# A change to a kernel

A Trainium2 kernel in raw Bass. Each change is traced through the code before it is run; then its result is given, and at the end why.

## The inputs

From the reference program:

~~~python
kernel_name = 'mk_sandwich_d2_jaxref_r8_bc1ee3'
~~~

The reference program's inputs, by name, type and shape:

~~~text
L0_attn_x: float32 [16, 256, 128]
L0_attn_Wq: float32 [128, 128]
L0_attn_Wk1: float32 [128, 128]
L0_attn_Wk2: float32 [128, 128]
L0_attn_Wv: float32 [128, 128]
L0_attn_Wo: float32 [128, 128]
L0_attn_lambda_logit: float32 [16]
L0_ffn_wqkv: float32 [2, 128, 1536]
L0_ffn_q_scale: float32 [2, 64]
L0_ffn_k_scale: float32 [2, 64]
L0_ffn_wo: float32 [2, 512, 128]
L0_ffn_ln_g: float32 [2, 128]
L0_ffn_ln_b: float32 [2, 128]
L0_ffn_w1: float32 [2, 128, 682]
L0_ffn_b1: float32 [2, 682]
L0_ffn_w2: float32 [2, 341, 128]
L0_ffn_b2: float32 [2, 128]
L1_attn_A: float32 [32, 32]
L1_attn_Bm: float32 [32, 32]
L1_attn_C: float32 [128, 32]
L1_attn_D: float32 [128]
L1_attn_W_in: float32 [32, 128]
L1_attn_b_in: float32 [32]
L1_ffn_router_w: float32 [8, 128]
L1_ffn_w_gate: float32 [8, 128, 256]
L1_ffn_w_up: float32 [8, 128, 256]
L1_ffn_w_down: float32 [8, 256, 128]
~~~

## The kernel

This version passes the check below. Parts that the changes do not touch are left out, as marked.

~~~python
import numpy as np
import concourse.bass as bass
from concourse import mybir
from contextlib import ExitStack
FP32 = mybir.dt.float32
BF16 = mybir.dt.bfloat16
ALU = mybir.AluOpType
ACT = mybir.ActivationFunctionType
AX = mybir.AxisListType
P = 128
D = 128
BATCH = 16
# ... lines 13 to 16 left out
class Signal:
    opened = []
    def __init__(self, sem, per, base=0):
        self.sem, self.per, self.base = sem, per, base + 1
        self.opened.append(self)
    def early(self, k):
        return k + 1
    def at(self, pair, half, k):
        return pair * (2 * self.per) + (half * self.per + k + self.base)
class Chain(Signal):
    def __init__(self, sem, per, base=0):
# ... lines 28 to 30 left out
        self.eng, self.pair, self.half, self.k = eng, pair, half, 0
# ... lines 32 to 61 left out
def differential_attention(nc, X, F, consts, weights, load_later, scale_tables):
# ... lines 63 to 68 left out
    with ExitStack() as ctx:
        sb = lambda name, shape, dt=FP32: ctx.enter_context(nc.sbuf_tensor("a_" + name, shape, dt))
        ps = lambda name, shape: ctx.enter_context(nc.psum_tensor("a_" + name, shape, FP32))
        sem = lambda name: lent(nc.alloc_semaphore("a_" + name))
# ... lines 73 to 102 left out
        USES, PRE = 8, 4
        misc_full = Signal(sem("misc_full"), USES, PRE)
        misc_free = Signal(sem("misc_free"), USES, PRE)
# ... lines 106 to 135 left out
        def _(pool):
# ... lines 137 to 157 left out
            pool.wait_ge(misc_free.sem, misc_free.early(2))
# ... lines 159 to 179 left out
        def _(dve):
# ... lines 181 to 226 left out
            def floored(pair, half, t):
                q = (half - 1) % 2
                dve.wait_ge(misc_full.sem, misc_full.at(pair, half, E_OT0 + t + 1))
# ... lines 230 to 264 left out
            dve.wait_ge(rs_ready.sem, rs_ready.early(1))
# ... lines 266 to 268 left out
            for pair in range(LAST):
                for half in range(2):
                    own.begin(dve, pair, half)
                    for s in range(H):
# ... lines 273 to 288 left out
                        if s == 7:
                            dve.wait_ge(rs_ready.sem, rs_ready.at(pair, half, 1))
                            dve.wait_ge(misc_full.sem, misc_full.at(pair, half - 1, P_XNT + 1))
# ... lines 292 to 334 left out
        def _(act):
# ... lines 336 to 352 left out
            def move_ot(pair, half, g):
                act.wait_ge(summed.sem, summed.at(pair, half, GH // 2 * (g + 1)))
                if g == 0:
                    act.wait_ge(misc_full.sem, misc_full.at(pair, half, E_OT1 + 1))
                act.activation(OT[:, g, :], psO[:, :], ACT.Copy).then_inc(otmoved.sem, 1)
            def copy(dst, src, full, scale=1.0):
                act.wait_ge(misc_full.sem, full)
                act.activation(dst, src, ACT.Copy, scale=scale).then_inc(misc_free.sem, 1)
# ... lines 361 to 373 left out
            for n, use in enumerate((P_XNT, P_Q, P_K, P_V)):
                prepare(use, 0, misc_full.early(n + 1))
            exps(0, 0, 0)
            for pair in range(LAST):
                for half in range(2):
                    p = (half + 1) % 2
                    for s in range(H):
                        if s == 7:
                            copy(OnT[:, :], psM[:, 0:T], misc_full.at(pair, half, E_ONT + 1))
                        if s == 9:
                            act.wait_ge(added.sem, added.at(pair, half, 0))
                            copy(y[:, :, :], psM[:, T:512].rearrange("p (t n) -> p t n", t=QT),
                                 misc_full.at(pair, half, E_Y + 1))
                        if 10 <= s <= 13:
# ... lines 388 to 394 left out
                            prepare(use, p, misc_full.at(pair, half, use + 1))
# ... lines 396 to 405 left out
            copy(OnT[:, :], psM[:, 0:T], misc_full.at(LAST, 0, E_ONT + 1))
            act.wait_ge(added.sem, added.at(LAST, 0, 0))
            copy(y[:, :, :], psM[:, T:512].rearrange("p (t n) -> p t n", t=QT), misc_full.at(LAST, 0, E_Y + 1))
            ln.apply(act, LAST - 1, ln.tiles(F, LAST - 1))
        @block.tensor
        def _(pe):
# ... lines 412 to 453 left out
            def use_misc(use, p, free):
# ... lines 455 to 480 left out
                ins.then_inc(misc_full.sem, 1)
            pe.wait_ge(zeroed, 12)
            pe.wait_ge(xn_ready.sem, xn_ready.early(1))
            for n, use in enumerate((P_XNT, P_Q, P_K, P_V)):
                use_misc(use, 0, misc_free.early(n))
            pe.wait_ge(misc_free.sem, misc_free.early(PRE))
# ... lines 487 to 512 left out
class Layernorms:
    G = 4
    def __init__(self, nc, ctx, name, src, minus_half):
        sem = lambda n: lent(nc.alloc_semaphore(name + n))
# ... lines 517 to 557 left out
    def apply_tile(self, act, g, dst, t):
        if t == 0:
            act.wait_ge(self.shift_ready, g + 1)
        return act.activation(dst[:, t, :], self.tiles(self.src, g)[:, t, :], ACT.Identity,
                              bias=self.shift[:, g, t:t + 1], scale=self.rs[:, g, t:t + 1])
def window_attention(nc, name, F, consts, w):
# ... lines 564 to 572 left out
    with ExitStack() as ctx:
        sb = lambda n, shape, dt=FP32: ctx.enter_context(nc.sbuf_tensor(name + n, shape, dt))
        ps = lambda n, shape: ctx.enter_context(nc.psum_tensor(name + n, shape, FP32))
        sem = lambda n: lent(nc.alloc_semaphore(name + n))
# ... lines 577 to 599 left out
        U_TQ0, U_TK0, U_V0, U_TQ1, U_TK1, U_WO, U_V2, U_HT = range(8)
        USES, PRE = 8, 9
        PEELED = ((U_HT, 0), (U_V0, 0), (U_V2, 0), (U_HT, 1), (U_TQ0, 0), (U_TK0, 0), (U_TQ1, 0),
                  (U_TK1, 0), (U_HT, 2))
        bank = lambda use: (PRE + use) % 2
        misc_full = Signal(sem("misc_full"), USES, PRE)
        misc_free = Signal(sem("misc_free"), USES, PRE)
        qk_full = Signal(sem("qk_full"), QT, 2 * QT)
        squared = Signal(sem("squared"), QT, 2 * QT)
        ss_ready = Signal(sem("ss_ready"), QT, 2 * QT)
        rn_ready = Signal(sem("rn_ready"), QT, 2 * QT)
        parts = Signal(sem("parts"), QT, 2 * QT)
        summed = Signal(sem("summed"), QT, 2 * QT)
        qk_ready = Signal(sem("qk_ready"), QT, 2 * QT)
        scored = Signal(sem("scored"), NP)
        maxed = Signal(sem("maxed"), NP)
        exped = Signal(sem("exped"), NP, 2)
        mixed = Signal(sem("mixed"), NP, 2)
        turned = Signal(sem("turned"), NP, 2)
        evaced = Signal(sem("evaced"), NP, 2)
        pved = Signal(sem("pved"), NP, 2)
        otmoved = Signal(sem("otmoved"), NP, 1)
        stage_full = Signal(sem("stage_full"), 1, 3)
        v_moved = [sem("v_moved_even"), sem("v_moved_odd")]
        zeroed = sem("zeroed")
        cleared = sem("cleared")
        own = Chain(sem("own"), CHAIN_B, 4)
        block = ctx.enter_context(nc.Block())
        LAST = BATCH // 2
        def f_of(pair, half):
            return F[:, bass.ds((pair * 2 + (half + 1)) * QT, QT), :]
        @block.sync
        def _(sp):
            open_signals(sp)
            def move_v(p):
                sp.dma_start(v[0:64, p, 1, :], v[64:P, p, 0, :]).then_inc(v_moved[p], 16)
                sp.dma_start(v[64:P, p, 1, :], v[0:64, p, 2, :]).then_inc(v_moved[p], 16)
            sp.wait_ge(cleared, 3)
            sp.wait_ge(misc_free.sem, misc_free.early(3))
            move_v(0)
            for pair in range(LAST):
                for half in range(2):
                    sp.wait_ge(misc_free.sem, misc_free.at(pair, half, U_V2 + 1))
                    move_v(1 - half)
            sp.wait_ge(v_moved[0], 32 * (LAST + 1))
            sp.wait_ge(v_moved[1], 32 * LAST)
        @block.gpsimd
        def _(pool):
            def stage(pair, half):
                pool.tensor_copy(staged[:, :, :], f_of(pair, half)).then_inc(stage_full.sem, 1)
            def root_norms(pair, half, t):
                pool.wait_ge(ss_ready.sem, ss_ready.at(pair, half, t + 1))
                pool.tensor_tensor(rn[:, t, :], ss[:, t, :], minus_half[:, 0:2 * H], ALU.pow).then_inc(rn_ready.sem, 1)
            stage(0, 0)
            for tile in (dT, v, OT):
                pool.memset(tile[:, 1], 0.0).then_inc(cleared, 1)
            pool.wait_ge(misc_full.sem, misc_full.early(1))
            stage(0, 1)
            for t in range(QT):
                root_norms(0, -2, t)
            pool.wait_ge(misc_full.sem, misc_full.early(4))
            stage(0, 2)
            for t in range(QT):
                root_norms(0, -1, t)
            for pair in range(LAST):
                for half in range(2):
                    pool.wait_ge(misc_full.sem, misc_full.at(pair, half - 1, U_HT + 1))
                    stage(pair, half + 3)
                    for t in range(QT):
                        root_norms(pair, half, t)
        @block.vector
        def _(dve):
            src = psQ[:, :].rearrange("p (a h e) -> p a h e", a=2, e=HD)
            out = part[:, :, :].rearrange("p b (a h e) -> p b a h e", a=2, e=HD)
            tab = lambda a, t, lo, n: a[:, t, :, lo:lo + n].unsqueeze(2).broadcast_to([P, 2, H, n])
            def norms(pair, half, t):
                dve.wait_ge(squared.sem, squared.at(pair, half, t + 1))
                dve.wait_ge(rn_ready.sem, rn_ready.at(pair, half, t - 1))
                own.mark(dve.tensor_reduce(ss[:, t, :], sq[:, :].rearrange("p (h e) -> p h e", e=HD),
                                           axis=AX.X, op=ALU.add))
# ... lines 680 to 694 stand in the diff
                    dve.wait_ge(misc_full.sem, used)
                dve.tensor_tensor(qk[:, t, :].rearrange("p (h e) -> p h e", e=HD),
                                  rot[:, :].rearrange("p (h e) -> p h e", e=HD),
                                  rn[:, t, :].unsqueeze(2).broadcast_to([P, 2 * H, HD]), ALU.mult)\
                   .then_inc(qk_ready.sem, 1)
            def maxima(pair, half, g):
                s = g % 2
                dve.wait_ge(scored.sem, scored.at(pair, half, g + 1))
                dve.tensor_reduce(nm[:, s, :], psS[:, s, :].rearrange("p (w k) -> p w k", k=P), axis=AX.X,
                                  op=ALU.max, negate=True).then_inc(maxed.sem, 1)
            def inverse(pair, half, g):
                s = g % 2
                dve.wait_ge(exped.sem, exped.at(pair, half, g + 1))
                return own.mark(dve.reciprocal(rz[:, s, :], Z[:, s, :]))
            def normalise(pair, half, g, k):
                s = g % 2
                dve.wait_ge(turned.sem, turned.at(pair, half, g - 1))
                own.wait(k)
                dve.tensor_tensor(d[:, s], E[:, s], rz[:, s, :].unsqueeze(2).broadcast_to([P, NW, P]), ALU.mult)\
                   .then_inc(mixed.sem, 1)
            def residual(pair, half, full, m):
                dve.wait_ge(misc_full.sem, full)
                fs = f_of(pair, half - 1)
                dve.tensor_tensor(fs, psM[:, m, 0:T].rearrange("p (t n) -> p t n", t=QT), fs, ALU.add)\
                   .then_inc(misc_free.sem, 1)
            dve.memset(hT[:, :, 0:1], 0.0).then_inc(zeroed, 1)
            dve.memset(psO[:, :], 0.0).then_inc(zeroed, 1)
# ... lines 722 to 739 stand in the diff
                for half in range(2):
                    own.begin(dve, pair, half)
                    for s in range(NP):
                        k = inverse(pair, half, s)
# ... lines 744 to 754 stand in the diff
                            residual(pair, half, misc_full.at(pair, half, U_WO + 1), bank(U_WO))
                            rotate(pair, half, 1)
                    own.end()
            residual(LAST, 0, misc_full.at(LAST, 0, 1), bank(0))
        @block.scalar
        def _(act):
            def exps(pair, half, g):
                s = g % 2
                act.wait_ge(maxed.sem, maxed.at(pair, half, g + 1))
                act.wait_ge(mixed.sem, mixed.at(pair, half, g - 1))
                for n in range(NW):
                    ins = act.activation(E[:, s, n, :], psS[:, s, n * P:(n + 1) * P], ACT.Exp, bias=nm[:, s, n:n + 1],
                                         accum_out=Z[:, s, n:n + 1])
                ins.then_inc(exped.sem, 1)
            def evac_d(pair, half, g):
                s = g % 2
                act.wait_ge(turned.sem, turned.at(pair, half, g + 1))
                act.wait_ge(pved.sem, pved.at(pair, half, g - 1))
                act.activation(dT[:, s].rearrange("p w j q -> p (w j q)"), psT[:, :], ACT.Copy)\
                   .then_inc(evaced.sem, 1)
            def move_ot(pair, half, g, p):
                act.wait_ge(pved.sem, pved.at(pair, half, g + 1))
                if g == 0:
                    act.wait_ge(misc_full.sem, misc_full.at(pair, half - 1, U_WO + 1))
                act.activation(OT[:, p, g, :], psO[:, :], ACT.Copy).then_inc(otmoved.sem, 1)
            def square(pair, half, t):
                act.wait_ge(qk_full.sem, qk_full.at(pair, half, t + 1))
                act.wait_ge(ss_ready.sem, ss_ready.at(pair, half, t))
                act.activation(sq[:, :], psQ[:, :], ACT.Square).then_inc(squared.sem, 1)
            def use_copy(use, p, full, m):
                act.wait_ge(misc_full.sem, full)
                if use == U_HT:
                    act.activation(hT[0:64, p, :], psM[0:64, m, 0:T], ACT.Copy)
                    ins = act.activation(hT[64:P, p, 1:T], psM[64:P, m, 0:T - 1], ACT.Copy)
                elif use in (U_V0, U_V2):
                    ins = act.activation(v[:, p, 2 * (use == U_V2), :], psM[:, m, :], ACT.Copy)
                elif use in (U_TQ0, U_TQ1):
                    n = 2 * (use == U_TQ1)
                    for j in range(2):
                        rows = slice(64 * j, 64 * j + 64)
                        ins = act.activation(qm[rows, p, :, n:n + 2, j, :],
                                             psM[rows, m, :].rearrange("p (g w q) -> p g w q", w=2, q=64), ACT.Copy)
                else:
                    c = P * (use == U_TK1)
                    ins = act.activation(kT[:, p, :, c:c + P], psM[:, m, :].rearrange("p (n t) -> p n t", t=P), ACT.Copy)
                ins.then_inc(misc_free.sem, 1)
            act.wait_ge(zeroed, 1)
            for signal, n in ((exped, 2), (mixed, 2), (turned, 2), (evaced, 2), (pved, 1)):
                act.sem_inc(signal.sem, n)
            for n, (use, batch) in enumerate(PEELED):
                if use == U_TQ0:
                    act.wait_ge(zeroed, 3)
                    act.wait_ge(cleared, 3)
                use_copy(use, batch % 2, misc_full.early(n + 1), n % 2)
                if n < 2:
                    square(0, -2, n)
                if use == U_TK0:
                    square(0, -1, 0)
            exps(0, 0, 0)
            square(0, -1, 1)
            for pair in range(LAST):
                for half in range(2):
                    copy = lambda use: use_copy(use, 1 - half, misc_full.at(pair, half, use + 1), bank(use))
                    for s in range(NP):
                        exps(pair, half + (s + 1) // NP, (s + 1) % NP)
                        if s in (0, 2):
                            square(pair, half, s // 2)
                        if s != 2:
                            copy((U_TQ0, U_TQ1, None, U_V2)[s])
                        evac_d(pair, half, s)
                        if s < 2:
                            copy((U_TK0, U_TK1)[s])
                        if s == 3:
                            copy(U_HT)
                        move_ot(pair, half - (s == 0), (s - 1) % NP, 1 - half if s == 0 else half)
                        if s == 0:
                            act.wait_ge(pved.sem, pved.at(pair, half, 0))
                            copy(U_V0)
            move_ot(LAST, -1, NP - 1, 1)
        @block.tensor
        def _(pe):
            def scores(pair, half, g):
                s, p = g % 2, half % 2
                pe.wait_ge(exped.sem, exped.at(pair, half, g - 1))
                pe.matmul(psS[:, s, :], identb[:, :], behind[:, :], start=True, stop=False)
                for n in range(NW):
                    ins = pe.matmul(psS[:, s, n * P:(n + 1) * P], qm[:, p, g, n].rearrange("p j q -> p (j q)"),
                                    kT[:, p, g, KEYS[n]:KEYS[n] + P], start=False, stop=(n == NW - 1))
                ins.then_inc(scored.sem, 1)
            def turn(pair, half, g):
                s = g % 2
                pe.wait_ge(mixed.sem, mixed.at(pair, half, g + 1))
                pe.wait_ge(evaced.sem, evaced.at(pair, half, g))
                for n in range(NW):
                    ins = pe.transpose(psT[:, n * P:(n + 1) * P], d[:, s, n, :], ident[:, :])
                ins.then_inc(turned.sem, 1)
            def outputs(pair, half, g):
                s, p = g % 2, half % 2
                pe.wait_ge(evaced.sem, evaced.at(pair, half, g + 1))
                pe.wait_ge(otmoved.sem, otmoved.at(pair, half, g))
                out = lambda j: psO[64 * j:64 * j + 64, :]
                vh = lambda j, t: v[:, p, t, (2 * g + j) * HD:(2 * g + j + 1) * HD]
                for j in range(2):
                    pe.matmul(out(j)[:, 0:P], vh(j, 0), dT[:, s, 0:2, j, :], start=True, stop=True)
                for j in range(2):
                    pe.matmul(out(j)[:, P:192], vh(j, 1), dT[:, s, 2, j, :], start=True, stop=True)
                for j in range(2):
                    ins = pe.matmul(out(j)[:, 192:T], vh(j, 2), dT[:, s, 3, j, :], start=True, stop=True)
                ins.then_inc(pved.sem, 1)
# ... lines 864 to 869 stand in the diff
                ins.then_inc(qk_full.sem, 1)
            def use_misc(use, free, p, m):
                out = psM[:, m, :]
                pe.wait_ge(misc_free.sem, free)
                if use == U_HT:
                    for t in range(QT):
                        ins = pe.transpose(out[:, t * P:(t + 1) * P], staged[:, t, :], ident[:, :])
                elif use == U_WO:
                    for t in range(QT):
                        for n in range(NP):
                            ins = pe.matmul(out[:, t * P:(t + 1) * P], OT[:, p, n, t * P:(t + 1) * P], wo[:, n, :],
                                            start=(n == 0), stop=(n == NP - 1))
                elif use in (U_V0, U_V2):
                    t = P * (use == U_V2)
                    ins = pe.matmul(out, hT[:, p, t:t + P], wv[:, :], start=True, stop=True)
                else:
                    t, a = int(use in (U_TQ1, U_TK1)), int(use in (U_TK0, U_TK1))
                    for n in range(NP):
                        ins = pe.transpose(out[:, n * P:(n + 1) * P],
                                           qk[:, t, a * W + n * P:a * W + (n + 1) * P], ident[:, :])
                ins.then_inc(misc_full.sem, 1)
            for n, (use, batch) in enumerate(PEELED):
                if n == 1:
                    pe.wait_ge(misc_free.sem, misc_free.early(1))
                    project(0, -2, 0)
                if n == 2:
                    project(0, -2, 1)
                if use == U_HT:
                    pe.wait_ge(stage_full.sem, stage_full.early(1 + batch))
                if use in (U_TQ0, U_TQ1):
                    pe.wait_ge(qk_ready.sem, qk_ready.early(1 + (use == U_TQ1)))
                if n < 2:
                    use_misc(use, misc_free.early(0), 0, n)
                else:
                    use_misc(use, misc_free.early(n - 1), 0, n % 2)
                if use == U_TK0:
                    pe.wait_ge(misc_free.sem, misc_free.early(4))
                    project(0, -1, 0)
            pe.wait_ge(misc_free.sem, misc_free.early(PRE))
            pe.wait_ge(zeroed, 3)
            pe.wait_ge(cleared, 3)
            scores(0, 0, 0)
            scores(0, 0, 1)
            project(0, -1, 1)
            project(0, 0, 0)
            for pair in range(LAST):
                for half in range(2):
                    use = lambda u: use_misc(u, misc_free.at(pair, half, u - 1 + (u in (U_V2, U_HT))), 1 - half,
                                             bank(u))
                    for s in range(NP):
                        if s == 2:
                            pe.wait_ge(misc_free.sem, misc_free.at(pair, half, U_TK1 + 1))
                        scores(pair, half + (s + 2) // NP, (s + 2) % NP)
                        if s < 2:
                            pe.wait_ge(qk_ready.sem, qk_ready.at(pair, half - 1, s + 1))
                        if s != 2:
                            use((U_TQ0, U_TQ1, None, U_V2)[s])
                        turn(pair, half, s)
                        if s == 2:
                            pe.wait_ge(otmoved.sem, otmoved.at(pair, half, 0))
                        if s == 3:
                            pe.wait_ge(stage_full.sem, stage_full.at(pair, half, 1))
                        use((U_TK0, U_TK1, U_WO, U_HT)[s])
                        if s == 1:
                            pe.wait_ge(v_moved[half], pair * 32 + 32)
                        outputs(pair, half - 1 if s == 0 else half, (s - 1) % NP)
                        if s == 0:
                            use(U_V0)
                        if s == 1:
                            project(pair, half, 1)
                        if s == 3:
                            pe.wait_ge(misc_free.sem, misc_free.at(pair, half, U_HT + 1))
                            project(pair, half + 1, 0)
            outputs(LAST, -1, NP - 1)
            pe.wait_ge(otmoved.sem, otmoved.at(LAST, 0, 0))
            use_misc(U_WO, misc_free.at(LAST, 0, 0), 1, bank(0))
def feed_forward(nc, name, F, consts, w, X=None):
    NT = 4
    N = NT * P
    PAIRS = TILES // NT // 2
# ... lines 950 to 954 left out
    with ExitStack() as ctx:
        sb = lambda n, shape, dt=FP32: ctx.enter_context(nc.sbuf_tensor(name + n, shape, dt))
        ps = lambda n, shape: ctx.enter_context(nc.psum_tensor(name + n, shape, FP32))
        sem = lambda n: lent(nc.alloc_semaphore(name + n))
# ... lines 959 to 1105 left out
        def _(act):
            def take_x(full):
                act.wait_ge(x_full.sem, full)
                act.activation(hT[:, :], psX[:, :], ACT.Identity, scale=lg[:, 0:1], bias=lb[:, 0:1])\
# ... lines 1110 to 1116 left out
            take_x(x_full.early(1))
# ... lines 1118 to 1132 left out
        def _(pe):
# ... lines 1134 to 1138 left out
            turn_x(xn_ready.early(1))
# ... lines 1140 to 1171 left out
        sem = lambda n: lent(nc.alloc_semaphore("s_" + n))
# ... lines 1173 to 1254 left out
NE = 8
NT = 4
# ... lines 1257 to 1259 left out
SLOTS = 2 * TILES + NE
# ... lines 1261 to 1264 left out
        self.eng, self.sem, self.n = eng, sem, 0
# ... lines 1266 to 1279 left out
def mixture_of_experts(nc, X, F, out, rows, results, consts, c, w, ws, states, filled, fills):
# ... lines 1281 to 1288 left out
    with ExitStack() as ctx:
        sb = lambda n, shape, dt=FP32: ctx.enter_context(nc.sbuf_tensor("mx_" + n, shape, dt))
        ps = lambda n, shape: ctx.enter_context(nc.psum_tensor("mx_" + n, shape, FP32))
        sem = lambda n: nc.alloc_semaphore("mx_" + n)
# ... lines 1293 to 1303 left out
        both = sb("both", [P, GROUPS, NT, NE])
# ... lines 1305 to 1316 left out
        used = sb("used", [P, SLOTS, NE])
# ... lines 1318 to 1421 left out
        def _(dve):
# ... lines 1423 to 1480 left out
            def tiles_of_experts():
# ... lines 1482 to 1497 left out
                mark(dve.tensor_tensor(used[:, :, :], past[:, :, :],
                                       need[:, :].unsqueeze(1).broadcast_to([P, SLOTS, NE]), ALU.mult))
                last()
                mark(dve.tensor_reduce(begin[:, :], used[:, :, :], axis=AX.X, op=ALU.add))
# ... lines 1502 to 1600 left out
        def _(act):
# ... lines 1602 to 1639 left out
            act.activation(sg[:, :, :], top[:, :, 0:2], ACT.Exp, scale=-1.0).then_inc(expd, 1)
# ... lines 1641 to 1649 left out
            for g in range(GROUPS + 2):
                if g < GROUPS:
                    act.wait_ge(fetched[g], 32)
                    for t in range(NT):
                        ins = act.activation(ln.tiles(F, g)[:, t, :], ln.tiles(F, g)[:, t, :], ACT.Copy,
                                             scale=sg[:, g * NT + t, 0:1])
# ... lines 1656 to 1768 left out
def build(nc, ins, consts_in, out, stop=None):
    with ExitStack() as ctx:
        sb = lambda name, shape, dt=FP32: ctx.enter_context(nc.sbuf_tensor(name, shape, dt))
        sem = lambda name: nc.alloc_semaphore(name)
# ... lines 1773 to 1786 left out
        for k, n, src, at in (("identb", P, "ident", 0), ("causal", P, "causal", 1), ("behind", 4 * P, "behind", 2)):
# ... lines 1788 to 1799 left out
        for l in range(2):
            n = str(l)
            w = {"wqk": sb("wqk" + n, [P, 1024]), "wv": sb("wv" + n, [P, 512]), "wo": sb("wo" + n, [P, 4, D]),
                 "cos": sb("cos" + n, [P, QT, 2, 64]), "sin": sb("sin" + n, [P, QT, 2, 64]),
                 "scale": sb("scale" + n, [P, 2, 64]), "scaler": sb("scaler" + n, [P, 2, 64])}
# ... lines 1805 to 1807 left out
            for a, k in enumerate(("q_scale", "k_scale")):
                s = ins[k][l, :]
                later += [(w["scale"][:, a, :], row(s)), (w["scaler"][:, a, 0:32], row(s[32:64])),
# ... lines 1811 to 1836 left out
        with nc.Block() as block:
# ... lines 1838 to 1859 left out
            def _(act):
                act.wait_ge(loaded, 16 * len(first))
                act.activation(neglam[:, :], neglam[:, :], ACT.Exp, scale=-1.0).then_inc(ready, 1)
# ... lines 1863 to 1894 left out
        def scale_tables(dve):
            dve.wait_ge(loaded_later, 16 * len(later))
            for w in wB:
                for tab, s in (("cos", "scale"), ("sin", "scaler")):
# ... lines 1899 to 1930 left out
def constants():
# ... lines 1932 to 1944 left out
    half = np.arange(0, 64, 2).astype(f)
# ... lines 1946 to 1949 left out
    scale = base[None] ** ((t - f(128)) / f(32))[:, None]
    scale = np.concatenate([scale] * 2, -1)
    sign = np.where(np.arange(64) < 32, -1, 1).astype(f)
    both = lambda a: np.stack([f(8) * a * scale, a / scale], 1)
# ... lines 1954 to 2002 left out
~~~

## The check

Each version is built for the chip and then run in the instruction-level simulator with its race detector on. The run must end, and the outputs must be finite and agree with the reference within bounds. A version can fail by a data race, a semaphore race, a deadlock, NaN or inf, wrong values, a read of memory that it has not written, or a refusal by the build. The simulator fills memory that was never written with NaN and refuses most reads of bytes that still belong to an earlier tile. The race detector takes semaphore waits and drains, with what follows from them, as order. Queue order serves between TensorE's matmuls and transposes, except in the row-tile case below; on another engine it does not order a compute instruction's write after an earlier compute instruction's read, whatever the distance. It also counts as data races, when nothing orders them, two engines on one PSUM bank and 32-partition quadrant, reads included; two matmuls from different row tiles of one tiling mode into one bank and quadrant; and two Pool instructions in which different Q7 cores both read or both write the same 16 partitions, the cores being counted from each operand's start partition. A wait on an engine's compute instruction covers its earlier compute instructions. Most reads of SBUF or PSUM bytes last written under another tensor's name are refused, padding included.

## Change 1, to the kernel above

~~~diff
--- before.py
+++ after.py
@@ -680,15 +680,17 @@
                 own.last()
                 dve.tensor_scalar(ss[:, t, :], ss[:, t, :], 1e-24, None, ALU.max).then_inc(ss_ready.sem, 1)
             def rotate(pair, half, t):
+                dve.wait_ge(qk_full.sem, qk_full.at(pair, half, t + 1))
                 dve.wait_ge(summed.sem, summed.at(pair, half, t))
                 dve.tensor_tensor(out[:, 0], src, tab(cos, t, 0, HD), ALU.mult)
                 R = HD // 2
                 dve.tensor_tensor(out[:, 1, :, :, 0:R], src[:, :, :, R:HD], tab(sin, t, 0, R), ALU.mult)
                 dve.tensor_tensor(out[:, 1, :, :, R:HD], src[:, :, :, 0:R], tab(sin, t, R, R), ALU.mult)\
                    .then_inc(parts.sem, 1)
-            def scale(pair, half, t, used=None):
+            def add_parts(pair, half, t):
                 dve.wait_ge(parts.sem, parts.at(pair, half, t + 1))
                 dve.tensor_tensor(rot[:, :], part[:, 0, :], part[:, 1, :], ALU.add).then_inc(summed.sem, 1)
+            def scale(pair, half, t, used=None):
                 dve.wait_ge(summed.sem, summed.at(pair, half, t + 1))
                 dve.wait_ge(rn_ready.sem, rn_ready.at(pair, half, t + 1))
                 if used is not None:
@@ -722,18 +724,21 @@
             dve.memset(qm[:], 0.0).then_inc(zeroed, 1)
             own.begin(dve, 0, 0)
             own.restart(0)
+            rotate(0, -2, 0)
             norms(0, -2, 0)
-            rotate(0, -2, 0)
+            add_parts(0, -2, 0)
+            rotate(0, -2, 1)
+            scale(0, -2, 0)
             norms(0, -2, 1)
-            scale(0, -2, 0)
-            rotate(0, -2, 1)
-            norms(0, -1, 0)
+            add_parts(0, -2, 1)
             scale(0, -2, 1)
             rotate(0, -1, 0)
+            norms(0, -1, 0)
+            add_parts(0, -1, 0)
             maxima(0, 0, 0)
+            rotate(0, -1, 1)
+            scale(0, -1, 0, misc_full.early(PRE))
             norms(0, -1, 1)
-            scale(0, -1, 0, misc_full.early(PRE))
-            rotate(0, -1, 1)
             assert own.k == 4
             own.restart(own.k)
             for pair in range(LAST):
@@ -744,11 +749,13 @@
                         maxima(pair, half + (s + 1) // NP, (s + 1) % NP)
                         normalise(pair, half, s, k)
                         if s == 0:
+                            add_parts(pair, half - 1, 1)
                             scale(pair, half - 1, 1, misc_full.at(pair, half, 0))
                             norms(pair, half, 0)
                         if s == 1:
                             rotate(pair, half, 0)
                         if s == 2:
+                            add_parts(pair, half, 0)
                             scale(pair, half, 0, misc_full.at(pair, half, U_TK0 + 1))
                             norms(pair, half, 1)
                         if s == 3:
@@ -864,6 +871,7 @@
             def project(pair, half, t):
                 p = half % 2
                 pe.wait_ge(parts.sem, parts.at(pair, half, t))
+                pe.wait_ge(squared.sem, squared.at(pair, half, t))
                 for n in range(2):
                     ins = pe.matmul(psQ[:, n * W:(n + 1) * W], hT[:, p, t * P:(t + 1) * P],
                                     wqk[:, n * W:(n + 1) * W], start=True, stop=True)
~~~

### Trace

1. The diff, in order.
- `rotate` gains a wait on `qk_full.at(pair, half, t + 1)`. It reads `psQ` and writes `part`.
- The add of `part` into `rot` leaves `scale` and becomes `add_parts`, which waits `parts` and increments `summed`.
- The peeled DVE calls are reordered. For (-2,0), (-2,1), (-1,0) and (-1,1), `rotate` now stands before `norms`.
- The pair loop gains `add_parts` before both `scale` calls.
- `project` gains a wait on `squared.at(pair, half, t)` before overwriting `psQ`.

2. Values for the counted signals. `Signal` stores `base + 1`, and `early(k)` is `k + 1`, so one increment is assumed present at opening (`open_signals` is left out). With QT = 2, as the loops over t and the 256-column layout suggest, per = 2 and stored base = 5. `at(0, -2, 0)` = -4 + 0 + 5 = 1, met from the opening. `at(0, -2, 1)` = 2, `at(0, -1, 0)` = 3, `at(0, -1, 1)` = 4, `at(0, 0, 0)` = 5.

3. `project`: may PE now overwrite `psQ` before a reader has finished? `project(0,-2,1)` waits `parts` >= 2, so the final rotate product of tile 0 is complete, and a wait on it covers the earlier products. It waits `squared` >= 2, so `square(0,-2,0)` is complete. Both readers are covered by lines; the new wait is needed because rotate no longer follows square. This closes.

4. `add_parts`: is `part` stable and `rot` free? It waits `parts.at(t+1)`, and the next `rotate` waits `summed.at(t)` of the following tile, which is that add. In the peel, `rotate(0,-2,1)` needs `summed` >= 2, supplied by `add_parts(0,-2,0)`. For `rot`, `add_parts(0,-2,1)` overwrites what `scale(0,-2,0)` read. Between them `norms(0,-2,1)` waits `rn_ready.at(0,-2,0)` = 1, which says nothing about scale. `scale` increments `qk_ready`, but the printed wait chain does reach DVE through no obvious early line here, so this WAR on one engine is a second doubt. In the old order `scale(0,-2,0)` and the add of `scale(0,-2,1)` likewise had `rotate(0,-2,1)` and `norms(0,-1,0)` between. The latter waited `squared.at(0,-1,0)`'s successor, 4, reachable only after PE's U_TQ0 wait on `qk_ready`. The new order lacks that wait before `add_parts(0,-2,1)`: its `norms(0,-2,1)` waits only `squared` >= 3, whose square follows `qk_full` 3 and `ss_ready` 2. Neither follows scale. `own.last()` lies inside `norms`, but its body is left out, so whether it covers scale is not settled.

5. Deadlock in the peel? `rotate(0,-2,0)` needs `qk_full` 2 from `project(0,-2,0)`. `rotate(0,-2,1)` needs `project(0,-2,1)`, which needs `parts` 2 and `squared` 2, both available. `rotate(0,-1,0)` needs `qk_full` 4; PE reaches it after U_TQ0 and U_TK0, which need `qk_ready` 2 from `scale(0,-2,0)`, earlier on DVE. `maxima(0,0,0)` follows all nine copies; U_TQ1 needs `qk_ready` 3 from `scale(0,-2,1)`, also earlier. `project(0,-1,1)` needs `parts` 4 and `squared` 4, available; `rotate(0,-1,1)` can then run. `project(0,0,0)` needs `squared` 5, from `square(0,-1,1)` after `exps(0,0,0)`, which needs `maxima(0,0,0)`, earlier. No cycle shows.

6. Reordered peel: what separates `rotate` from `square` on `psQ`? `rotate(0,-2,0)` reads `src`, a view of `psQ[:, :]`, after `qk_full` >= 2. `act.activation(sq[:, :], psQ[:, :], ACT.Square)` waits `qk_full` >= 2 and `ss_ready.at(0,-2,0)` = 1, already met. Thus both readers are released by the same matmul. In the old order `norms` came first, and its `squared.at(0,-2,1)` = 2 put the square before rotate. Now that wait stands after rotate. In the other direction, `square` would need a wait on `parts` or something later; it has none.
The Trainium skill's PSUM page says two engines on one bank and quadrant collide, reads against reads included. Both read all 128 partitions and all of `psQ`'s columns, so the same banks.

7. Other tiles. For (-2,1), square needs `ss_ready` 2, from `norms(0,-2,0)`, which precedes `rotate(0,-2,1)`; again unordered. (-1,0) and (-1,1) have the same form. In the pair loop `norms(pair, half, 0)` at s = 0 precedes `rotate` at s = 1, and `norms` of tile 1 at s = 2 precedes `rotate` at s = 3. Those are ordered by `squared`, so a middle trip and the last trip hold for `psQ`.

8. Ranking. The certain fault is the peel's first tile: ACT's square and DVE's rotate read the same `psQ` banks after one `qk_full`, with no order either way. The possible `rot` overwrite of step 4 is later and of the same class. No hang precedes them. The forecast is a data race reported as a PSUM bank conflict.

Verdict before the run: it fails with a data race (chance of passing: 3 in 100).

### Result

The version failed with a data race.

~~~text
PsumBankConflict: PSUM bank conflict (core 0): DVE READ(b0psQ) and the earlier Activation READ(b0psQ) both use PSUM bank 0, partitions 0-31, and nothing orders them: the earlier instruction is Activation instruction #1487 and engine DVE is only synchronized with Activation instructions through #1486.
Prior Instruction I-14666 : ACT Activation wait:S[b0ss_ready]>=1 out=[dt.float32@b0sq_set:[[1024, 128], [1, 1024]]] in=[dt.float32@b0psQ_set:[[1024, 128], [1, 1024]], 0, 1, 0] func=ActivationFunctionType.Square  update:S[b0squared]++1
Current Instruction I-13603 : DVE TensorTensor wait:S[b0summed]>=1 out=[dt.float32@b0part_set:[[2048, 128], [1, 1024]]] in=[dt.float32@b0psQ_set:[[1024, 128], [1, 1024]], dt.float32@cos0_set:[[256, 128], [64, 2], [0, 8], [1, 64]]] op=AluOpType.mult 
~~~

## Trying a fix

Step 6 found it. ACT #1487 is `square(0, -2, 0)` (`ss_ready` >= 1); DVE I-13603 is the first product of `rotate(0, -2, 0)` (`summed` >= 1). Both read `b0psQ`. The added `qk_full` wait must become a wait on this tile's `squared`, covering every rotate.

~~~diff
--- before.py
+++ after.py
@@ -681,5 +681,5 @@
                 dve.tensor_scalar(ss[:, t, :], ss[:, t, :], 1e-24, None, ALU.max).then_inc(ss_ready.sem, 1)
             def rotate(pair, half, t):
-                dve.wait_ge(qk_full.sem, qk_full.at(pair, half, t + 1))
+                dve.wait_ge(squared.sem, squared.at(pair, half, t + 1))
                 dve.wait_ge(summed.sem, summed.at(pair, half, t))
                 dve.tensor_tensor(out[:, 0], src, tab(cos, t, 0, HD), ALU.mult)
~~~

Each square waits for its `qk_full`, so `squared` orders both the projection and ACT's read before rotate. No cycle appears: square of each later tile needs `ss_ready` from a norms already issued, and `square(0, -1, 1)` needs `maxima(0, 0, 0)`, also earlier. The `rot` overwrite of step 4 is likely covered by `own.last()`, since the marked reduction follows scale. The left-out `Chain` body is the remaining risk. Chance of passing: 90 in 100.

The patched version passed the check.

The pass confirms that `squared` orders the two `psQ` reads without a deadlock; the patched version was not run on a chip. It is a cure: it gives up only the conflicting overlap of square and rotate. "must become" is too strong, since adding the `squared` wait beside `qk_full` would order the same reads. The forecast guessed at `own.last()` and `Chain`, which are left out. No other printed place needs mending.

## Why change 1 failed

The check decides the case: two engines on one PSUM bank and 32-partition quadrant conflict unless ordered, reads included. Before the change, `norms(0, -2, 0)` stood ahead of `rotate(0, -2, 0)`, and its wait on `squared` put the square first.

A chip could be harmed: the Trainium skill's PSUM page says that a ScalarE read against a VectorE read there raises `PSUM_COLLISION`, and colliding readers mostly get wrong data. That needs overlap in time.

The trace in hindsight. Step 6 decided it, and the run named that pair. Recounted, the four peeled `norms` waits on `squared` run from 2 to 5, and `rotate` in the patched version waits for the same counts.

Step 2 rested on QT = 2 as inferred; the `cos0_set` row of 256 (QT × 2 × 64) confirms it. Step 4 left open whether `add_parts(0, -2, 1)` may overwrite `rot` before `scale(0, -2, 0)` has read it. The patched version keeps that order and passed, so the checker finds it ordered, likely through `own.last()`. The pass also bears out the absence of a cycle in step 5 for the patched form.

Step 3 called the new wait in `project` needed. That held while rotate did not follow square. In the patched version `parts.at(pair, half, t)` already follows the square of the tile before, so that wait adds no order.

To carry over. When a reordering moves one reader of a PSUM tile ahead of the call whose wait followed another engine's read of it, check what now orders the two reads; a shared wait on the producing matmul does not.
